# A change to a kernel

A Trainium2 kernel in raw Bass for eight cores. Each change is traced through the code before it is run; then its result is given, and at the end why.

## The reference

~~~python
import numpy as np
import jax
import jax.numpy as jnp
def _softmax(x, axis=-1):
    return jax.nn.softmax(x, axis=axis)
def _gelu(x):
    return jax.nn.gelu(x, approximate=True)
def _silu(x):
    return jax.nn.silu(x)
def _sigmoid(x):
    return jax.nn.sigmoid(x)
def _layernorm(x, axis=-1, eps=1e-5):
    m = jnp.mean(x, axis=axis, keepdims=True)
    v = jnp.var(x, axis=axis, keepdims=True)
    return (x - m) / jnp.sqrt(v + eps)
def _scatter_add(tgt, idx, src, axis=0):
    return tgt.at[idx].add(src)
def _segment_sum(src, seg, n):
    return jax.ops.segment_sum(src, seg, n)
kernel_name = 'mk_sandwich_d1_jaxref_1024_4b3356'
def setup_inputs(seed: int = 0):
    np.random.seed(seed)
    _w = jnp.asarray
    def _L0_attn_setup():
        import jax, jax.numpy as jnp
        import numpy as np
        B, S, D = (4, 2048, 1024)
        key = jax.random.key(seed)
        ks = jax.random.split(key, 7)
        s = 1.0 / np.sqrt(D)
        return {'x': jax.random.normal(ks[0], (B, S, D), dtype=jnp.float32), 'Wq': jax.random.normal(ks[1], (D, D), dtype=jnp.float32) * s, 'bq': jnp.zeros((D,), dtype=jnp.float32), 'Wk': jax.random.normal(ks[2], (D, D), dtype=jnp.float32) * s, 'bk': jnp.zeros((D,), dtype=jnp.float32), 'Wv': jax.random.normal(ks[3], (D, D), dtype=jnp.float32) * s, 'bv': jnp.zeros((D,), dtype=jnp.float32)}
    _L0_attn_in = _L0_attn_setup()
    def _L0_ffn_setup():
        import jax, jax.numpy as jnp
        import numpy as np
        from jax import lax
        DIM = 1024
        N_EXPERTS = 16
        TOPK = 4
        N_GROUPS = 4
        TOPK_GROUPS = 2
        ROUTE_SCALE = 1.0
        INTER = 512
        SHARED_INTER = 2 * INTER
        def _gate(x, gate_w):
            T = x.shape[0]
            logits = x @ gate_w.T
            scores = jax.nn.softmax(logits.astype(jnp.float32), axis=-1)
            original_scores = scores
            g = scores.reshape(T, N_GROUPS, N_EXPERTS // N_GROUPS)
            group_scores = g.max(axis=-1)
            _, gidx = lax.top_k(group_scores, TOPK_GROUPS)
            gmask = jnp.zeros_like(group_scores).at[jnp.arange(T)[:, None], gidx].set(1.0)
            masked = (g * gmask[..., None]).reshape(T, N_EXPERTS)
            _, indices = lax.top_k(masked, TOPK)
            weights = jnp.take_along_axis(original_scores, indices, axis=1)
            weights = weights * ROUTE_SCALE
            return (weights.astype(x.dtype), indices)
        key = jax.random.key(seed)
        ks = jax.random.split(key, 8)
        s = lambda fan_in: 1.0 / np.sqrt(fan_in)
        return {'x': jax.random.normal(ks[0], (2, 1024, DIM), dtype=jnp.float32), 'gate_w': jax.random.normal(ks[1], (N_EXPERTS, DIM), dtype=jnp.float32) * s(DIM), 'w1': jax.random.normal(ks[2], (N_EXPERTS, DIM, INTER), dtype=jnp.float32) * s(DIM), 'w2': jax.random.normal(ks[3], (N_EXPERTS, INTER, DIM), dtype=jnp.float32) * s(INTER), 'w3': jax.random.normal(ks[4], (N_EXPERTS, DIM, INTER), dtype=jnp.float32) * s(DIM), 'ws1': jax.random.normal(ks[5], (DIM, SHARED_INTER), dtype=jnp.float32) * s(DIM), 'ws2': jax.random.normal(ks[6], (SHARED_INTER, DIM), dtype=jnp.float32) * s(SHARED_INTER), 'ws3': jax.random.normal(ks[7], (DIM, SHARED_INTER), dtype=jnp.float32) * s(DIM)}
    _L0_ffn_in = _L0_ffn_setup()
    _d = {
        "L0_attn_x": _L0_attn_in["x"],
        "L0_attn_Wq": _L0_attn_in["Wq"],
        "L0_attn_bq": _L0_attn_in["bq"],
        "L0_attn_Wk": _L0_attn_in["Wk"],
        "L0_attn_bk": _L0_attn_in["bk"],
        "L0_attn_Wv": _L0_attn_in["Wv"],
        "L0_attn_bv": _L0_attn_in["bv"],
        "L0_ffn_gate_w": _L0_ffn_in["gate_w"],
        "L0_ffn_w1": _L0_ffn_in["w1"],
        "L0_ffn_w2": _L0_ffn_in["w2"],
        "L0_ffn_w3": _L0_ffn_in["w3"],
        "L0_ffn_ws1": _L0_ffn_in["ws1"],
        "L0_ffn_ws2": _L0_ffn_in["ws2"],
        "L0_ffn_ws3": _L0_ffn_in["ws3"],
    }
    _x0 = _d["L0_attn_x"]
    _d["L0_attn_x"] = jax.random.normal(jax.random.fold_in(jax.random.key(seed), 1), (16, 2048, 1024), dtype=_x0.dtype)
    del _x0
    return _d
def reference(L0_attn_x, L0_attn_Wq, L0_attn_bq, L0_attn_Wk, L0_attn_bk, L0_attn_Wv, L0_attn_bv, L0_ffn_gate_w, L0_ffn_w1, L0_ffn_w2, L0_ffn_w3, L0_ffn_ws1, L0_ffn_ws2, L0_ffn_ws3):
    def _L0_attn_ref(x, Wq, bq, Wk, bk, Wv, bv):
        import jax, jax.numpy as jnp
        import numpy as np
        B, S, D = (4, 2048, 1024)
        q = jnp.einsum('bsd,ed->bse', x, Wq) + bq
        k = jnp.einsum('bsd,ed->bse', x, Wk) + bk
        v = jnp.einsum('bsd,ed->bse', x, Wv) + bv
        d_k = k.shape[-1]
        scores = jnp.einsum('bqd,bkd->bqk', q, k) / jnp.sqrt(jnp.float32(d_k))
        weights = jax.nn.softmax(scores, axis=-1)
        out = jnp.einsum('bqk,bqd->bkd', weights, v)
        return out
    def _L0_ffn_ref(x, gate_w, w1, w2, w3, ws1, ws2, ws3):
        import jax, jax.numpy as jnp
        import numpy as np
        from jax import lax
        DIM = 1024
        N_EXPERTS = 16
        TOPK = 4
        N_GROUPS = 4
        TOPK_GROUPS = 2
        ROUTE_SCALE = 1.0
        INTER = 512
        SHARED_INTER = 2 * INTER
        def _gate(x, gate_w):
            T = x.shape[0]
            logits = x @ gate_w.T
            scores = jax.nn.softmax(logits.astype(jnp.float32), axis=-1)
            original_scores = scores
            g = scores.reshape(T, N_GROUPS, N_EXPERTS // N_GROUPS)
            group_scores = g.max(axis=-1)
            _, gidx = lax.top_k(group_scores, TOPK_GROUPS)
            gmask = jnp.zeros_like(group_scores).at[jnp.arange(T)[:, None], gidx].set(1.0)
            masked = (g * gmask[..., None]).reshape(T, N_EXPERTS)
            _, indices = lax.top_k(masked, TOPK)
            weights = jnp.take_along_axis(original_scores, indices, axis=1)
            weights = weights * ROUTE_SCALE
            return (weights.astype(x.dtype), indices)
        shape = x.shape
        xt = x.reshape(-1, DIM)
        T = xt.shape[0]
        weights, indices = _gate(xt, gate_w)
        c = jnp.zeros((T, N_EXPERTS), dtype=xt.dtype)
        c = c.at[jnp.arange(T)[:, None], indices].add(weights)
        h1 = jnp.einsum('td,edi->tei', xt, w1)
        h3 = jnp.einsum('td,edi->tei', xt, w3)
        a = jax.nn.silu(h1) * h3
        y = jnp.einsum('tei,eid,te->td', a, w2, c)
        z = jax.nn.silu(xt @ ws1) * (xt @ ws3) @ ws2
        return (y + z).reshape(shape)
    x = L0_attn_x
    x = x + _layernorm(_L0_attn_ref(_layernorm(x, axis=-1), L0_attn_Wq, L0_attn_bq, L0_attn_Wk, L0_attn_bk, L0_attn_Wv, L0_attn_bv), axis=-1)
    x = x + _layernorm(_L0_ffn_ref(_layernorm(x, axis=-1), L0_ffn_gate_w, L0_ffn_w1, L0_ffn_w2, L0_ffn_w3, L0_ffn_ws1, L0_ffn_ws2, L0_ffn_ws3), axis=-1)
    return x
~~~

## The kernel

This version passes the check below. Parts that the changes do not touch are left out, as marked.

~~~python
import numpy as np
import contextlib
import concourse.bass as bass
import concourse.mybir as mybir
# ... lines 5 to 10 stand in the diff
ALU = mybir.AluOpType
AX = mybir.AxisListType
P = 128
D = 1024
DS = D // P
INTER = 512
NEXP = 16
TOPK = 4
EPS = 1e-5
NCORES = 8
NB = 2
S = 2048
TT = S // P
NT = NB * TT
NTOK = NB * S
CH = 512
# ... lines 27 to 36 stand in the diff
HALVES = [1 if kind == "R" else 2 for kind, _ in UNITS]
H0 = [sum(HALVES[:n]) for n in range(NU)]
PAIRS = []
# ... lines 40 to 44 left out
COMB = [2 * blk + q for _, blk, _ in PAIRS for q in range(2)]
def roots_at(p):
    turn, _, kind = PAIRS[p]
# ... lines 48 to 52 left out
        self.eng = eng
        self.sem = sem
        self.n = 0
    def after(self, instruction):
        instruction.then_inc(self.sem, 1)
        self.n += 1
        self.eng.wait_ge(self.sem, self.n)
def y_bank(n, q, dh):
    c = 4 * n + 2 * q + dh
    return 5 + c % 2 if n < NA else 4 + c % 3
# ... lines 63 to 68 left out
def build():
# ... lines 70 to 78 left out
    w1 = nc.dram_tensor("w1", [NEXP, D, INTER], F32, kind="ExternalInput").ap()
    w2 = nc.dram_tensor("w2", [NEXP, INTER, D], F32, kind="ExternalInput").ap()
    w3 = nc.dram_tensor("w3", [NEXP, D, INTER], F32, kind="ExternalInput").ap()
    ws1 = nc.dram_tensor("ws1", [D, 2 * INTER], F32, kind="ExternalInput").ap()
    ws2 = nc.dram_tensor("ws2", [2 * INTER, D], F32, kind="ExternalInput").ap()
# ... lines 84 to 92 stand in the diff
    with contextlib.ExitStack() as ctx:
# ... lines 94 to 96 left out
        identb = sb("identb", P, BF16)
# ... lines 98 to 103 left out
        pcol = sb("pcol", 1, F32)
        iota16 = sb("iota16", NEXP, F32)
# ... lines 106 to 110 left out
        Sc = sb("Sc", NT * NEXP, F32)
# ... lines 112 to 116 left out
        RA = sb("RA", 16384, F32)
        RV = sb("RV", 16384, BF16)
        RG = sb("RG", 8192, F32)
        RX = sb("RX", 16384, BF16)
        RM = sb("RM", 8192, BF16)
        RT_ = sb("RT", 8192, BF16)
        PS = ent(nc.psum_tensor("PS", [P, 4096], F32))
        def sem(name):
            return ent(nc.semaphore(name))
        def ring(name, n):
            return [sem(f"{name}{i}") for i in range(n)]
        d_small, d_wv, d_wq, d_wk = sem("d_small"), sem("d_wv"), sem("d_wq"), sem("d_wk")
        d_x0, d_x1 = ring("d_x0", 4), ring("d_x1", 2)
# ... lines 130 to 147 stand in the diff
        Wv_b, Wq_b, Wk_b = RAb[:, 0:8192], RAb[:, 8192:16384], RAb[:, 16384:24576]
# ... lines 149 to 157 left out
        xn2b = [RGb[:, 14336 + i * 1024:14336 + (i + 1) * 1024] for i in range(2)]
        gtmp = RA[:, 14336:16384]
# ... lines 160 to 170 left out
        RVf = RV[:].bitcast(F32)
        eq = [RV[:, k * 512:(k + 1) * 512] for k in range(4)]
# ... lines 173 to 176 left out
        ptmp = RVf[:, 2816:3328]
        smask = RVf[:, 3328:3840]
        cmp79 = RVf[:, 3840:3840 + RT * NEXP]
        o_ = 3840 + RT * NEXP
        posf = RVf[:, o_:o_ + 128]
        pdf = RVf[:, o_ + 128:o_ + 256]
        pmf = RVf[:, o_ + 256:o_ + 384]
        pdi = RVf[:, o_ + 384:o_ + 512].bitcast(I32)
        n_e = RVf[:, o_ + 512:o_ + 528]
        t_e = RVf[:, o_ + 528:o_ + 544]
# ... lines 187 to 208 stand in the diff
        SW1, SW3, SW2 = RX[:, 0:8192], RX[:, 8192:16384], RM
        W1, W3, W2 = RAb[:, 0:4096], RAb[:, 4096:8192], RAb[:, 8192:12288]
# ... lines 211 to 221 stand in the diff
            return PS[:, i * 512:(i + 1) * 512].bitcast(BF16)
        def rows(t, i, n=P):
            return t[i * n:(i + 1) * n, :]
        def blocks(ap, a):
            return ap.rearrange("p (a t) -> p a t", a=a)
        def col(ap, i):
            return ap[:, i:i + 1]
# ... lines 229 to 234 left out
        def mrstd(s):
            return lnm[:, 4 * s + 3:4 * s + 4]
# ... lines 237 to 249 left out
        def y_evicted(eng, n, q, dh):
# ... lines 251 to 255 left out
            elif kind == "R":
                eng.wait_ge(v_y, 2 * i + q + 1)
            else:
                eng.wait_ge(v_z, 4 * (n - FIRST_B) + 2 * q + dh + 1)
        def xg_landed(eng, n):
# ... lines 261 to 269 stand in the diff
            q.dma_start(out=RA[0:DS, 13312:13312 + P], in_=bkd).then_inc(d_small, 16)
            q.dma_start(out=RA[0:NEXP, 14336:14336 + D], in_=gate_w).then_inc(d_small, 16)
            q.dma_start(out=bvr[:], in_=bvd.to_broadcast([P, D])).then_inc(d_small, 16)
            q.wait_ge(t_setup, 1)
            for gti in range(TT):
                if gti >= 4:
                    q.wait_ge(v_n1, gti - 3)
                q.dma_start(out=xs(gti), in_=rows(x_in, gti)).then_inc(d_x0[gti % 4], 16)
            q.wait_ge(v_r, TT)
            for gti in (TT, TT + 1):
                q.dma_start(out=xs(gti), in_=rows(x_in, gti)).then_inc(d_x1[gti % 2], 16)
            def load_residual(i):
# ... lines 282 to 289 stand in the diff
                for kb in range(TT):
                    i = b * TT + kb
                    q.wait_ge(v_x1, i + 1)
                    q.dma_start(out=rows(x1d, i), in_=xr[i % 4]).then_inc(d_x1s[i % 4], 16)
# ... lines 294 to 296 left out
                    if kb >= 1:
                        store_xn2(i - 1)
                        if kb + 3 < TT:
                            q.wait_ge(s_xn2, i)
                            q.wait_ge(d_x1s[(i - 1) % 4], 16 * ((i - 1) // 4 + 1))
                            load_residual(i + 3)
                    if b == 1 and kb == 3:
                        q.wait_ge(t_V, NT)
                        for k in range(2):
# ... lines 306 to 368 stand in the diff
                                in_=W[512 * h:512 * h + 512, :].rearrange("(a p) d -> p a d", p=P)).then_inc(landed, 16)
            g.memset(identb[:], 0.0)
# ... lines 371 to 380 left out
            def convert(k):
# ... lines 382 to 384 left out
                src, dst, na = ((w1, wb1, 8), (w3, wb3, 8), (w2, wb2, 4))[piece]
# ... lines 386 to 393 left out
            for b in range(NB):
# ... lines 395 to 401 left out
                if b == 1:
                    g.wait_ge(v_n1, NT)
                    g.memset(Lt, 1.0)
# ... lines 405 to 410 stand in the diff
                    g.wait_ge(t_G, 2 * NCH * DS)
                    for W, dst, na in ((ws1, SW1, 8), (ws3, SW3, 8), (ws2, SW2, 8)):
# ... lines 413 to 416 left out
                for kb in range(TT):
                    i = b * TT + kb
                    g.wait_ge(s_xn2, i + 1)
                    if i >= 2:
                        g.wait_ge(d_xns[kb % 2], 16 * (i // 2))
                    g.tensor_copy(xn2b[kb % 2], tb[kb % 2]).then_inc(g_xb, 1)
# ... lines 423 to 428 stand in the diff
                                     bounds_check=last_w, oob_is_err=False).then_inc(landed, 16)
# ... lines 430 to 445 stand in the diff
            load_w(W3, wb3, 0, d_w3)
            load_w(W2, wb2, 0, d_w2)
            gather_x(NA + 2)
            for i in range(RT):
                n = NA + i
                if i + 1 < RT:
# ... lines 452 to 457 stand in the diff
                    gather_x(n + 3)
# ... lines 459 to 485 stand in the diff
            t.wait_ge(g_const, 1)
# ... lines 487 to 652 left out
            def unit_T(n, q):
                kind, i = UNITS[n]
                xg_landed(t, n)
                if n == 0 and q == 0:
                    t.wait_ge(s_xnT, NT)
# ... lines 658 to 664 stand in the diff
                hh = H0[n] + hf
                if kind == "R":
                    t.wait_ge(d_w1 if first else d_w3, 16 * (i + 1))
# ... lines 668 to 687 left out
            def down(n):
# ... lines 689 to 694 left out
                for q in range(2):
                    for dh in range(2):
# ... lines 697 to 703 left out
                        for a in range(na):
                            ins = t.matmul(bank(y_bank(n, q, dh)), ab[n % 2][:, a * 256 + q * P:a * 256 + (q + 1) * P],
                                           W[:, a * D + dh * 512:a * D + (dh + 1) * 512],
                                           start=(a == 0), stop=(a == na - 1))
                        ins.then_inc(t_y, 1)
# ... lines 709 to 724 stand in the diff
                if n >= 1:
                    down(n - 1)
# ... lines 727 to 737 stand in the diff
                        t.wait_ge(v_mm, 1)
                        t.wait_ge(g_late, 1)
                        t.wait_ge(s_xfT, NT)
                        t.matmul(bank(4), Lt, Mm, start=True, stop=True).then_inc(t_p1, 1)
                    hidden(n, 1, False)
                    if n == 1:
                        t.wait_ge(v_p1, 1)
# ... lines 745 to 755 stand in the diff
        @block.scalar
        def _(s):
            s.wait_ge(t_setup, 1)
            s.copy(bqk[:], bank(7)[:, 0:16])
            s.copy(gwT[:], bank(7)[:, 16:144]).then_inc(s_setup, 1)
# ... lines 761 to 772 left out
            def take_G(b):
                for cc in range(NCH):
                    for j in range(DS):
# ... lines 776 to 786 left out
                        s.activation(GT[:, j * S + cc * CH:j * S + (cc + 1) * CH], bank(4 + k % 2), AF.Identity,
                                     bias=col(bG, j), scale=1.0).then_inc(s_G, 1)
            def soft(b):
                for qb in range(TT):
# ... lines 791 to 794 left out
                    s.activation(Ab[:, qb * S:(qb + 1) * S], bank(4 * (qb % 2), 4), AF.Exp,
                                 bias=col(smx, 8 + i % 2), scale=ISQ, accum_out=col(smx, 4 + i % 2)).then_inc(s_exp, 1)
# ... lines 797 to 866 left out
            def silus(n, hf):
                hh = H0[n] + hf
                for j in range(2):
                    s.wait_ge(t_h1, 2 * hh + j + 1)
                    if hh >= 2:
                        s.wait_ge(v_mul, 2 * (hh - 2) + j + 1)
                    s.activation(silu[hh % 2][:, j * 512:(j + 1) * 512], bank(j), AF.Silu).then_inc(s_silu, 1)
            def take_y(n):
                kind, i = UNITS[n]
                for q in range(2):
# ... lines 877 to 885 stand in the diff
                    if roots_at(p) == (n, half):
                        sd(6 + c % 4, (v_stc, c + 2), s_sdc, 2)
                for p in range(len(PAIRS)):
# ... lines 889 to 895 stand in the diff
            for n in range(NU):
                if n + 1 < NU and n != NA - 1:
# ... lines 898 to 923 left out
        def _(v):
            own = Chain(v, v_own)
            def stats(slot, src, done):
                v.bn_stats(lnb[:, 12 * slot:12 * slot + 6], src[:, 0:512])
                own.after(v.bn_stats(lnb[:, 12 * slot + 6:12 * slot + 12], src[:, 512:1024]))
                v.bn_aggr(lnm[:, 4 * slot:4 * slot + 2], lnb[:, 12 * slot:12 * slot + 12]).then_inc(done, 1)
# ... lines 930 to 1104 left out
            def slots(tt):
                if tt == 0:
                    v.wait_ge(t_gm, NT)
                    for k in range(4):
# ... lines 1109 to 1145 stand in the diff
                    v.wait_ge(t_h3, 2 * hh + j + 1)
# ... lines 1147 to 1149 left out
                    v.tensor_tensor(out=ab[n % 2][:, hf * 1024 + j * 512:hf * 1024 + (j + 1) * 512],
                                    in0=silu[hh % 2][:, j * 512:(j + 1) * 512], in1=bank(2 + j), op=ALU.mult).then_inc(v_mul, 1)
            def take_y(n):
# ... lines 1153 to 1188 stand in the diff
                    own.after(inverse(6 + c % 4, (s_sdc, pair + 1)))
                    v.tensor_tensor(out=mrstd(6 + c % 4), in0=mrstd(6 + c % 4), in1=col(nma, COMB[c]),
                                    op=ALU.subtract).then_inc(v_mc, 1)
# ... lines 1192 to 1226 left out
            for n in range(NA):
                muls(n, 0)
                if n == 1:
# ... lines 1230 to 1254 stand in the diff
            take_y(FIRST_B - 1)
            for n in range(FIRST_B, NU + 1):
# ... lines 1257 to 1300 left out
~~~

## The check

Each version is built for the chip and then run in the instruction-level simulator with its race detector on. The run must end, and the outputs must be finite and agree with the reference within bounds. A version can fail by a data race, a semaphore race, a deadlock, NaN or inf, wrong values, a read of memory that it has not written, or a refusal by the build. The simulator fills memory that was never written with NaN and refuses most reads of bytes that still belong to an earlier tile.

## Change 1, to the kernel above

~~~diff
--- before.py
+++ after.py
@@ -5,6 +5,7 @@
 from concourse.bass_utils import run_bass_kernel_spmd
 F32 = mybir.dt.float32
 BF16 = mybir.dt.bfloat16
+F16 = mybir.dt.float16
 I32 = mybir.dt.int32
 U32 = mybir.dt.uint32
 AF = mybir.ActivationFunctionType
@@ -27,10 +28,12 @@
 NCH = S // CH
 ISQ = 1.0 / 32.0
 FAR = 4096
+XC = D + 2 * NEXP
+RS = 6
 RT = (NTOK * TOPK - 256) // 256 + NEXP
 NI = 2 * RT
 NBLK = NTOK // 256
-NA = 4
+NA = 6
 UNITS = [("A", k) for k in range(NA)] + [("R", i) for i in range(RT)] + [("B", k) for k in range(NA, NBLK)]
 NU = len(UNITS)
 FIRST_B = NA + RT
@@ -84,9 +87,8 @@
     ws3 = nc.dram_tensor("ws3", [D, 2 * INTER], F32, kind="ExternalInput").ap()
     out_t = nc.dram_tensor("out", [NTOK, D], F32, kind="ExternalOutput").ap()
     x1d = nc.dram_tensor("x1d", [NTOK, D], F32, kind="Internal").ap()
-    xn2d = nc.dram_tensor("xn2d", [NTOK, D], BF16, kind="Internal").ap()
-    zd = nc.dram_tensor("zd", [NA * 256, D], F32, kind="Internal").ap()
-    yd = nc.dram_tensor("yd", [RT * 256, D], F32, kind="Internal").ap()
+    xn2d = nc.dram_tensor("xn2d", [NTOK, XC // 2], F32, kind="Internal").ap()
+    zd = nc.dram_tensor("zd", [NTOK, D], F32, kind="Internal").ap()
     wb1 = nc.dram_tensor("wb1", [NEXP * P, 4096], BF16, kind="Internal").ap()
     wb3 = nc.dram_tensor("wb3", [NEXP * P, 4096], BF16, kind="Internal").ap()
     wb2 = nc.dram_tensor("wb2", [NEXP * P, 4096], BF16, kind="Internal").ap()
@@ -130,18 +132,19 @@
         d_xr, d_x1s, d_xns = ring("d_xr", 4), ring("d_x1s", 4), ring("d_xns", 2)
         d_cast, d_sw = ring("d_cast", 4), sem("d_sw")
         d_xs, d_xg, d_w1, d_w3, d_w2 = ring("d_xs", 3), ring("d_xg", 3), sem("d_w1"), sem("d_w3"), sem("d_w2")
-        d_y, d_yg, d_x1l, d_z, d_out = ring("d_y", 4), ring("d_yg", 2), ring("d_x1l", 4), ring("d_z", 4), ring("d_out", 4)
+        d_y, d_x1l, d_z, d_out = ring("d_y", 4), ring("d_x1l", 8), ring("d_z", 8), ring("d_out", 8)
+        d_zero, d_pb, d_add = sem("d_zero"), sem("d_pb"), ring("d_add", 4)
         t_setup, t_wvT, t_T, t_V, t_u, t_b, t_M, t_G = [sem("t_" + n) for n in ("setup", "wvT", "T", "V", "u", "b", "M", "G")]
         t_sc, t_av, t_gt, t_gm = [sem("t_" + n) for n in ("sc", "av", "gt", "gm")]
         t_x, t_h1, t_h3, t_y, t_p1, t_tot, t_oh = [sem("t_" + n) for n in ("x", "h1", "h3", "y", "p1", "tot", "oh")]
         v_own, v_bq, v_bG, v_st1, v_n1, v_r, v_V = [sem("v_" + n) for n in ("own", "bq", "bG", "st1", "n1", "r", "V")]
         v_nb, v_vs, v_sta, v_x1, v_stb, v_mb = [sem("v_" + n) for n in ("nb", "vs", "sta", "x1", "stb", "mb")]
         v_lmax, v_ek, v_mm, v_p1, v_pos, v_I, v_idx = [sem("v_" + n) for n in ("lmax", "ek", "mm", "p1", "pos", "I", "idx")]
-        v_mul, v_y, v_z, v_c, v_stc, v_mc = [sem("v_" + n) for n in ("mul", "y", "z", "c", "stc", "mc")]
+        v_mul, v_y, v_z, v_w, v_stc, v_mc = [sem("v_" + n) for n in ("mul", "y", "z", "w", "stc", "mc")]
         s_setup, s_wvT, s_sd1, s_xnT, s_u, s_M, s_G, s_exp = [sem("s_" + n) for n in ("setup", "wvT", "sd1", "xnT", "u", "M", "G", "exp")]
         s_sda, s_sdb, s_xn2, s_xfT, s_lg, s_lexp = [sem("s_" + n) for n in ("sda", "sdb", "xn2", "xfT", "lg", "lexp")]
         s_xT, s_silu, s_y, s_sdc, s_nrm = [sem("s_" + n) for n in ("xT", "silu", "y", "sdc", "nrm")]
-        g_own, g_const, g_xb, g_late, g_o = [sem("g_" + n) for n in ("own", "const", "xb", "late", "o")]
+        g_own, g_const, g_xb, g_late, g_zero, g_o = [sem("g_" + n) for n in ("own", "const", "xb", "late", "zero", "o")]
         block = ent(nc.Block())
         RAb = RA[:].bitcast(BF16)
         RGb = RG[:].bitcast(BF16)
@@ -187,22 +190,22 @@
         end_e = RVf[:, o_ + 544:o_ + 560]
         st_e = RVf[:, o_ + 560:o_ + 576]
         one_e = RVf[:, o_ + 576:o_ + 592]
-        eti = RVf[:, o_ + 592:o_ + 592 + RT]
         wif = RVf[:, o_ + 672:o_ + 672 + RT]
         lof = RVf[:, o_ + 752:o_ + 752 + NI]
-        o_ = 2 * (o_ + 912)
-        Jb = [RV[:, o_ + i * 512:o_ + (i + 1) * 512] for i in range(2)]
-        o_ += 1024
-        Ieq = RV[:, o_:o_ + 4 * NI]
-        o_ += 4 * NI
-        I2 = [RGb[:, i * 8 * NI:(i + 1) * 8 * NI] for i in range(2)]
+        los = RVf[:, o_ + 912:o_ + 912 + NI]
+        loz = RVf[:, o_ + 1072:o_ + 1072 + NI]
+        o_ = 2 * (o_ + 1232)
+        Jb = [RGb[:, i * 512:(i + 1) * 512].bitcast(F16) for i in range(RS)]
+        I2 = [RGb[:, RS * 512 + i * 4 * NI:RS * 512 + (i + 1) * 4 * NI].bitcast(F16) for i in range(RS)]
+        zeros = RG[:, 7168:8192]
         assert o_ <= 16384
         XNBf = XNB[:].bitcast(F32)
         iota158 = XNBf[:, 0:NI]
         iotai = XNBf[:, 160:160 + NI].bitcast(I32)
         Lt = XNB[:, 640:768]
         onesb = XNB[:, 768:896]
-        w4 = XNBf[:, 448:576]
+        iotah = XNBf[:, 448:448 + NI // 2].bitcast(F16)
+        tv = XNBf[:, 528:528 + NT]
         posi = XNBf[:, 576:704].bitcast(I32)
         lidx = XNBf[:, 704:704 + NI].bitcast(I32)
         widx = XNBf[:, 864:864 + RT].bitcast(I32)
@@ -211,11 +214,16 @@
         silu = [RA[:, 6144 + i * 1024:6144 + (i + 1) * 1024] for i in range(2)]
         ab = [RAb[:, 16384 + i * 2048:16384 + (i + 1) * 2048] for i in range(2)]
         Y = [RA[:, 10240 + i * 1024:10240 + (i + 1) * 1024] for i in range(4)]
-        Xg = [RT_[:, i * 2048:(i + 1) * 2048] for i in range(3)]
+        Xg = [RT_[:, i * 2 * XC:(i + 1) * 2 * XC] for i in range(3)]
         XT = [XS[:].bitcast(BF16)[:, i * 2048:(i + 1) * 2048] for i in range(2)]
-        yg = [RVf[:, 0:4096], RVf[:, 4096:8192]]
-        acc = [RG[:, i * 1024:(i + 1) * 1024] for i in range(4)]
-        x1l = [RG[:, 4096 + i * 1024:4096 + (i + 1) * 1024] for i in range(4)]
+        oh = gtmp[:, 0:RT * NEXP]
+        wsl = gtmp[:, RT * NEXP:RT * NEXP + NI]
+        eti = gtmp[:, RT * NEXP + 160:RT * NEXP + 160 + RT]
+        picked = [gtmp[:, RT * NEXP + 240 + i * NEXP:RT * NEXP + 240 + (i + 1) * NEXP] for i in range(4)]
+        acc = [RG[:, i * 1024:(i + 1) * 1024] for i in range(8)]
+        x1l = [RVf[:, i * 1024:(i + 1) * 1024] for i in range(8)]
+        def chance(n, h):
+            return Xg[n % 3][:, h * XC + D:(h + 1) * XC].bitcast(F32)
         def bank(i, w=1):
             return PS[:, i * 512:(i + w) * 512]
         def bankb(i):
@@ -261,9 +269,19 @@
             routed = UNITS[n][0] == "R"
             turns = [m for m in range(n % 3, n + 1, 3) if (UNITS[m][0] == "R") == routed]
             eng.wait_ge((d_xg if routed else d_xs)[n % 3], 32 * len(turns))
-        def all_stored(eng):
-            for i in range(4):
-                eng.wait_ge(d_y[i], 16 * len([m for m in range(2 * FIRST_B) if m % 4 == i]))
+        def y_free(eng, m):
+            j = m - 2 * NA
+            if j >= 4:
+                eng.wait_ge(d_add[j % 4], 16 * (j // 4))
+            elif m >= 4:
+                eng.wait_ge(d_y[m % 4], 16 * (m // 4))
+        def front_stored(eng):
+            for k in range(4):
+                eng.wait_ge(d_y[k], 16 * len(range(k, 2 * NA, 4)))
+            eng.wait_ge(d_zero, 16 * (NT - 2 * NA))
+        def all_added(eng):
+            for k in range(4):
+                eng.wait_ge(d_add[k], 16 * len(range(k, NI, 4)))
         @block.sync
         def _(q):
             q.dma_start(out=RA[0:DS, 12288:12288 + P], in_=bqd).then_inc(d_small, 16)
@@ -282,8 +300,15 @@
                 q.dma_start(out=xr[i % 4], in_=rows(x_in, i)).then_inc(d_xr[i % 4], 16)
             def store_xn2(i):
                 q.wait_ge(g_xb, i + 1)
-                q.dma_start(out=rows(xn2d, i), in_=xn2b[i % 2]).then_inc(d_xns[i % 2], 16)
+                q.dma_start(out=rows(xn2d, i)[:, 0:D // 2], in_=xn2b[i % 2].bitcast(F32)).then_inc(d_xns[i % 2], 16)
+            def store_chances(b):
+                q.wait_ge(v_ek, b + 1)
+                q.dma_start(out=xn2d[b * S:(b + 1) * S, D // 2:XC // 2].rearrange("(t p) c -> p t c", p=P),
+                            in_=Sc[:, b * 256:(b + 1) * 256].rearrange("p (t c) -> p t c", t=TT)
+                            ).then_inc(d_pb, 16)
             for b in range(NB):
+                if b == 1:
+                    store_chances(0)
                 q.wait_ge(t_sc, (b + 1) * TT)
                 for kb in range(4):
                     load_residual(b * TT + kb)
@@ -306,63 +331,66 @@
                             q.wait_ge(d_xns[k], 16 * (TT // 2))
                         for n in range(3):
                             for h in range(2):
-                                q.dma_start(out=Xg[n][:, h * D:(h + 1) * D],
-                                            in_=rows(xn2d, 2 * n + h)).then_inc(d_xs[n], 16)
+                                q.dma_start(out=Xg[n][:, h * XC:h * XC + D].bitcast(F32),
+                                            in_=rows(xn2d, 2 * n + h)[:, 0:D // 2]).then_inc(d_xs[n], 16)
                 store_xn2(b * TT + TT - 1)
             def load_rows(n):
                 q.wait_ge(t_x, 2 * (n - 3) + 2)
                 for k in range(2):
                     q.wait_ge(d_xns[k], 16 * (NT // 2))
                 for h in range(2):
-                    q.dma_start(out=Xg[n % 3][:, h * D:(h + 1) * D],
-                                in_=rows(xn2d, 2 * UNITS[n][1] + h)).then_inc(d_xs[n % 3], 16)
+                    q.dma_start(out=Xg[n % 3][:, h * XC:h * XC + D].bitcast(F32),
+                                in_=rows(xn2d, 2 * UNITS[n][1] + h)[:, 0:D // 2]).then_inc(d_xs[n % 3], 16)
             def store_y(n):
-                kind, i = UNITS[n]
                 for h in range(2):
                     m = 2 * n + h
-                    if kind == "A":
-                        q.wait_ge(s_y, 4 * n + 2 * h + 2)
-                        dst = rows(zd, 2 * i + h)
-                    else:
-                        q.wait_ge(s_y, 4 * NA + 2 * i + h + 1)
-                        q.wait_ge(v_y, 2 * i + h + 1)
-                        dst = rows(yd, 2 * i + h)
-                    q.dma_start(out=dst, in_=Y[m % 4]).then_inc(d_y[m % 4], 16)
-            for n in range(FIRST_B):
-                if 3 <= n + 2 < NA or n + 2 >= FIRST_B:
+                    q.wait_ge(s_y, 4 * n + 2 * h + 2)
+                    q.dma_start(out=rows(zd, m), in_=Y[m % 4]).then_inc(d_y[m % 4], 16)
+            def load_x1(c):
+                q.dma_start(out=x1l[c % 8], in_=rows(x1d, COMB[c])).then_inc(d_x1l[c % 8], 16)
+            def load_sum(c):
+                q.dma_start(out=acc[c % 8], in_=rows(zd, COMB[c])).then_inc(d_z[c % 8], 16)
+            q.wait_ge(g_zero, 1)
+            for m in range(2 * NA, NT):
+                q.dma_start(out=rows(zd, m), in_=zeros).then_inc(d_zero, 16)
+            for n in range(NA):
+                if n + 2 >= 3 and n + 2 < NA:
                     load_rows(n + 2)
                 if n >= 1:
                     store_y(n - 1)
-            store_y(FIRST_B - 1)
-            def finish(pair):
-                for h in range(2):
-                    c = 2 * pair + h
-                    q.wait_ge(g_o, c + 1)
-                    q.dma_start(out=rows(out_t, COMB[c]), in_=x1l[c % 4]).then_inc(d_out[c % 4], 16)
-            all_stored(q)
-            loaded = FIRST_B + 2
+                if n == 1:
+                    store_chances(1)
+            store_y(NA - 1)
+            q.wait_ge(v_idx, 1)
+            for k in range(4):
+                q.wait_ge(d_x1s[k], 16 * (NT // 4))
+            for c in range(8):
+                load_x1(c)
+            loaded = FIRST_B
+            while loaded < FIRST_B + 3:
+                load_rows(loaded)
+                loaded += 1
+            all_added(q)
+            for c in range(8):
+                load_sum(c)
             for pair, (n, blk, kind) in enumerate(PAIRS):
-                while loaded < min(n + 3, NU):
+                while loaded < min(n + 5, NU):
                     load_rows(loaded)
                     loaded += 1
-                for h in range(2):
-                    c = 2 * pair + h
-                    if c >= 4:
-                        q.wait_ge(d_out[c % 4], 16 * (c // 4))
-                    q.dma_start(out=x1l[c % 4], in_=rows(x1d, COMB[c])).then_inc(d_x1l[c % 4], 16)
-                    if kind == "A":
-                        if c >= 4:
-                            q.wait_ge(g_o, c - 3)
-                        q.dma_start(out=acc[c % 4], in_=rows(zd, COMB[c])).then_inc(d_z[c % 4], 16)
-                if pair >= 1:
-                    finish(pair - 1)
-            finish(len(PAIRS) - 1)
-            for i in range(4):
-                q.wait_ge(d_out[i], 16 * NT // 4)
+                for c in (2 * pair, 2 * pair + 1):
+                    q.wait_ge(g_o, c + 1)
+                    q.dma_start(out=rows(out_t, COMB[c]), in_=x1l[c % 8]).then_inc(d_out[c % 8], 16)
+                    if c + 8 < NT:
+                        load_sum(c + 8)
+                    if c >= 3 and c + 5 < NT:
+                        q.wait_ge(d_out[(c - 3) % 8], 16 * ((c - 3) // 8 + 1))
+                        load_x1(c + 5)
+            for i in range(8):
+                q.wait_ge(d_out[i], 16 * NT // 8)
         @block.gpsimd
         def _(g):
             own = Chain(g, g_own)
-            last_w, last_x, last_y = g.to_reg(NEXP * P - 1), g.to_reg(NTOK - 1), g.to_reg(RT * 256 - 1)
+            last_w, last_x = g.to_reg(NEXP * P - 1), g.to_reg(NTOK - 1)
             for W, dst, landed in ((Wq, Wq_b, d_wq), (Wk, Wk_b, d_wk), (Wv, Wv_b, d_wv)):
                 for h in range(2):
                     g.dma_start(out=blocks(dst, DS)[:, 4 * h:4 * h + 4, :],
@@ -405,6 +433,10 @@
                     g.memset(onesb, 1.0)
                     own.after(g.iota(iotai, pattern=[[1, NI]], base=0, channel_multiplier=0))
                     g.tensor_copy(iota158, iotai)
+                    own.after(g.tensor_copy(iotah, iotai))
+                    g.iota(iotai[:, 0:TT], pattern=[[P, TT]], base=1, channel_multiplier=1)
+                    own.after(g.iota(iotai[:, TT:NT], pattern=[[-P, TT]], base=-1, channel_multiplier=-1))
+                    g.tensor_copy(tv, iotai[:, 0:NT])
                     g.affine_select(out=Lt, in_=Lt, compare_op=ALU.is_gt, fill=0.0, base=0,
                                     pattern=[[1, P]], channel_multiplier=-1).then_inc(g_late, 1)
                     g.wait_ge(t_sc, NT)
@@ -423,6 +455,9 @@
                     if b == 0 and kb in (1, 4, 7, 10, 13, 15):
                         convert(next(turns))
             assert next(turns, None) is None
+            for k in range(2):
+                g.wait_ge(d_xns[k], 16 * (NT // 2))
+            g.memset(zeros, 0.0).then_inc(g_zero, 1)
             def load_w(dst, src, i, landed):
                 g.indirect_dma_start(out=dst, out_offset=None, in_=src,
                                      in_offset=bass.IndirectOffsetOnAxis(ap=col(widx, i), axis=0),
@@ -430,16 +465,29 @@
             def gather_x(n):
                 i = UNITS[n][1]
                 g.wait_ge(t_x, 2 * (n - 3) + 2)
+                if i >= 3:
+                    g.wait_ge(v_w, i - 1)
                 for h in range(2):
-                    g.indirect_dma_start(out=Xg[n % 3][:, h * D:(h + 1) * D], out_offset=None, in_=xn2d,
+                    g.indirect_dma_start(out=Xg[n % 3][:, h * XC:(h + 1) * XC].bitcast(F32), out_offset=None, in_=xn2d,
                                          in_offset=bass.IndirectOffsetOnAxis(ap=col(lidx, 2 * i + h), axis=0),
                                          bounds_check=last_x, oob_is_err=False).then_inc(d_xg[n % 3], 16)
             g.wait_ge(v_idx, 1)
             for k in range(4):
                 g.wait_ge(d_cast[k], 16 * 3 * NEXP // 4)
-            for k in range(2):
-                g.wait_ge(d_xns[k], 16 * (NT // 2))
+            g.wait_ge(d_pb, 32)
             g.wait_ge(t_av, NT)
+            def add_y(i, h):
+                m = 2 * (NA + i) + h
+                g.wait_ge(s_y, 4 * NA + 2 * i + h + 1)
+                g.wait_ge(v_y, 2 * i + h + 1)
+                j = 2 * i + h
+                if j >= 1:
+                    g.wait_ge(d_add[(j - 1) % 4], 16 * ((j - 1) // 4 + 1))
+                else:
+                    front_stored(g)
+                g.indirect_dma_start(out=zd, out_offset=bass.IndirectOffsetOnAxis(ap=col(lidx, 2 * i + h), axis=0),
+                                     in_=Y[m % 4], in_offset=None, bounds_check=last_x, oob_is_err=False,
+                                     compute_op=ALU.add).then_inc(d_add[j % 4], 16)
             gather_x(NA)
             load_w(W1, wb1, 0, d_w1)
             gather_x(NA + 1)
@@ -452,6 +500,7 @@
                     g.wait_ge(t_h1, 2 * (H0[n] + 1))
                     load_w(W1, wb1, i + 1, d_w1)
                 if i >= 1:
+                    add_y(i - 1, 0)
                     g.wait_ge(t_y, 4 * n)
                     load_w(W2, wb2, i, d_w2)
                 if i + 3 < RT:
@@ -459,27 +508,14 @@
                 if i + 1 < RT:
                     g.wait_ge(t_h3, 2 * (H0[n] + 1))
                     load_w(W3, wb3, i + 1, d_w3)
-            all_stored(g)
-            g.wait_ge(v_idx, 2)
-            def gather_y(c):
-                if c >= 2:
-                    g.wait_ge(v_c, c - 1)
-                for k in range(TOPK):
-                    g.indirect_dma_start(out=yg[c % 2][:, k * D:(k + 1) * D], out_offset=None, in_=yd,
-                                         in_offset=bass.IndirectOffsetOnAxis(ap=col(posi, 4 * COMB[c] + k), axis=0),
-                                         bounds_check=last_y, oob_is_err=False).then_inc(d_yg[c % 2], 16)
-            def add_x1(c):
+                if i >= 1:
+                    add_y(i - 1, 1)
+            add_y(RT - 1, 0)
+            add_y(RT - 1, 1)
+            for c in range(NT):
                 g.wait_ge(s_nrm, c + 1)
-                g.wait_ge(d_x1l[c % 4], 16 * (c // 4 + 1))
-                g.tensor_tensor(out=x1l[c % 4], in0=acc[c % 4], in1=x1l[c % 4], op=ALU.add).then_inc(g_o, 1)
-            for pair in range(len(PAIRS)):
-                gather_y(2 * pair)
-                gather_y(2 * pair + 1)
-                if pair >= 2:
-                    add_x1(2 * pair - 4)
-                    add_x1(2 * pair - 3)
-            for c in range(NT - 4, NT):
-                add_x1(c)
+                g.wait_ge(d_x1l[c % 8], 16 * (c // 8 + 1))
+                g.tensor_tensor(out=x1l[c % 8], in0=acc[c % 8], in1=x1l[c % 8], op=ALU.add).then_inc(g_o, 1)
         @block.tensor
         def _(t):
             t.wait_ge(d_small, 64)
@@ -658,7 +694,7 @@
                 if 2 * n + q >= 1:
                     t.wait_ge(s_xT, 2 * n + q)
                 for a in range(DS):
-                    ins = t.transpose(bankb(7)[:, a * P:(a + 1) * P], Xg[n % 3][:, q * D + a * P:q * D + (a + 1) * P], identb[:])
+                    ins = t.transpose(bankb(7)[:, a * P:(a + 1) * P], Xg[n % 3][:, q * XC + a * P:q * XC + (a + 1) * P], identb[:])
                 ins.then_inc(t_x, 1)
             def hidden(n, hf, first):
                 kind, i = UNITS[n]
@@ -709,16 +745,21 @@
             def slots(tt):
                 t.wait_ge(v_I, tt + 1)
                 for k in range(4):
-                    ins = t.matmul(bank(4)[:, 0:2 * NI], Jb[tt % 2][:, k * P:(k + 1) * P],
-                                   I2[tt % 2][:, k * 2 * NI:(k + 1) * 2 * NI],
+                    ins = t.matmul(bank(4)[:, 0:NI], Jb[tt % RS][:, k * P:(k + 1) * P],
+                                   I2[tt % RS][:, k * NI:(k + 1) * NI],
                                    start=(tt == 0 and k == 0), stop=(tt == NT - 1 and k == 3))
                 ins.then_inc(t_oh, 1)
+            def slot_run(first, count):
+                for tt in range(first, first + count):
+                    slots(tt)
             unit_T(0, 0)
             unit_T(0, 1)
             for n in range(NU):
                 if n + 1 < NU and n != NA - 1:
                     unit_T(n + 1, 0)
                 hidden(n, 0, True)
+                if n in (3, 4):
+                    slot_run(16 * n - 44, 4)
                 if n == 0:
                     gate_T(30)
                     gate_mm(29)
@@ -727,11 +768,15 @@
                 if n + 1 < NU and n != NA - 1:
                     unit_T(n + 1, 1)
                 hidden(n, 0, False)
+                if n in (3, 4):
+                    slot_run(16 * n - 40, 4)
                 if n == 0:
                     gate_T(31)
                     gate_mm(30)
                 if HALVES[n] == 2:
                     hidden(n, 1, True)
+                    if n in (3, 4):
+                        slot_run(16 * n - 36, 4)
                     if n == 0:
                         gate_mm(31)
                     if n == 1:
@@ -745,11 +790,10 @@
                         t.matmul(bank(4), onesb, Mm, start=True, stop=True).then_inc(t_tot, 1)
                 if n == 2:
                     t.wait_ge(v_pos, 1)
-                    for tt in range(8):
-                        slots(tt)
+                    slot_run(0, 4)
+                if n == 3:
+                    slot_run(16, 4)
                 if n == NA - 1:
-                    for tt in range(8, NT):
-                        slots(tt)
                     unit_T(n + 1, 0)
                     unit_T(n + 1, 1)
             down(NU - 1)
@@ -877,9 +921,13 @@
                     m = 2 * n + q
                     for dh in range(2 if kind == "A" else 1):
                         s.wait_ge(t_y, 4 * n + 2 * q + dh + 1)
-                        if m >= 4:
-                            s.wait_ge(d_y[m % 4], 16 * (m // 4))
-                        s.copy(Y[m % 4][:, dh * 512:(dh + 1) * 512], bank(y_bank(n, q, dh))).then_inc(s_y, 1)
+                        y_free(s, m)
+                        if kind == "A":
+                            s.copy(Y[m % 4][:, dh * 512:(dh + 1) * 512], bank(y_bank(n, q, dh))).then_inc(s_y, 1)
+                        else:
+                            s.wait_ge(v_w, i + 2)
+                            s.activation(Y[m % 4][:, 0:512], bank(y_bank(n, q, 0)), AF.Copy,
+                                         scale=col(wsl, 2 * i + q)).then_inc(s_y, 1)
             def combined(n, half):
                 for p in range(len(PAIRS)):
                     c = 2 * p
@@ -889,7 +937,7 @@
                     if norm_at(p) == (n, half):
                         for c in (2 * p, 2 * p + 1):
                             s.wait_ge(v_mc, c + 1)
-                            s.activation(acc[c % 4], acc[c % 4], AF.Identity, bias=mrstd(6 + c % 4),
+                            s.activation(acc[c % 8], acc[c % 8], AF.Identity, bias=mrstd(6 + c % 4),
                                          scale=rstd(6 + c % 4)).then_inc(s_nrm, 1)
             take_XT(0, 0)
             take_XT(0, 1)
@@ -1109,37 +1157,41 @@
                         v.wait_ge(d_x1s[k], 16 * (NT // 4))
                     for k in range(2):
                         v.wait_ge(d_xns[k], 16 * (NT // 2))
-                ie = Ieq.rearrange("p (k i) -> p k i", k=4)
-                i2 = I2[tt % 2].rearrange("p (k c i) -> p k c i", k=4, c=2)
-                if tt >= 1:
-                    v.wait_ge(v_I, tt)
-                own.after(v.tensor_tensor(out=ie, in0=iota158.rearrange("p (o i) -> p o i", o=1).to_broadcast([P, 4, NI]),
-                                          in1=pdf[:, 4 * tt:4 * tt + 4].rearrange("p (k o) -> p k o", o=1)
-                                          .to_broadcast([P, 4, NI]), op=ALU.is_equal))
-                if tt >= 2:
-                    v.wait_ge(t_oh, tt - 1)
-                v.tensor_tensor(out=Jb[tt % 2].rearrange("p (k j) -> p k j", k=4),
-                                in0=iota158[:, 0:P].rearrange("p (o j) -> p o j", o=1).to_broadcast([P, 4, P]),
-                                in1=pmf[:, 4 * tt:4 * tt + 4].rearrange("p (k o) -> p k o", o=1).to_broadcast([P, 4, P]),
-                                op=ALU.is_equal)
-                v.tensor_scalar(out=i2[:, :, 0, :], in0=ie, scalar1=col(pcol, 0), scalar2=None, op0=ALU.mult)
-                v.tensor_scalar(out=i2[:, :, 1, :], in0=ie, scalar1=float(tt), scalar2=None, op0=ALU.mult).then_inc(v_I, 1)
+                if tt >= RS:
+                    v.wait_ge(t_oh, tt - RS + 1)
+                for k in range(4):
+                    c = 4 * tt + k
+                    v.tensor_scalar(out=Jb[tt % RS][:, k * P:(k + 1) * P], in0=iotah[:, 0:P], scalar1=col(pmf, c),
+                                    scalar2=None, op0=ALU.is_equal)
+                    ins = v.tensor_scalar(out=I2[tt % RS][:, k * NI:(k + 1) * NI], in0=iotah, scalar1=col(pdf, c),
+                                          scalar2=col(tv, tt), op0=ALU.is_equal, op1=ALU.mult)
+                ins.then_inc(v_I, 1)
+            def slot_run(first, count):
+                for tt in range(first, first + count):
+                    slots(tt)
             def lists():
+                found = bank(4)[:, 0:NI]
                 v.wait_ge(t_oh, NT)
-                own.after(v.tensor_copy(lof, bank(4)[:, 0:NI]))
-                v.scalar_tensor_tensor(out=lidx, in0=bank(4)[:, NI:2 * NI], scalar=float(P), in1=lof,
-                                       op0=ALU.mult, op1=ALU.add).then_inc(v_idx, 1)
-            def weights():
-                wf = w4.rearrange("p (t k) -> p k t", k=4)
-                for k in range(4):
-                    own.after(v.tensor_tensor(out=ptmp.rearrange(e_t, e=NEXP), in0=eq[k].rearrange(e_t, e=NEXP),
-                                              in1=Sc[:].rearrange("p (t e) -> p e t", e=NEXP), op=ALU.mult))
-                    ins = v.tensor_reduce(out=wf[:, k:k + 1, :].rearrange("p o t -> p (o t)"),
-                                          in_=ptmp.rearrange("p (e t) -> p t e", e=NEXP), axis=AX.X, op=ALU.add)
-                    if k < 3:
-                        own.after(ins)
-                ins.then_inc(v_idx, 1)
-                v.wait_ge(v_idx, 2)
+                own.after(v.tensor_copy(lof, found))
+                v.tensor_scalar(out=los, in0=lof, scalar1=0.0, scalar2=float(S), op0=ALU.is_lt, op1=ALU.mult)
+                own.after(v.tensor_scalar(out=loz, in0=lof, scalar1=0.0, scalar2=float(2 * FAR), op0=ALU.is_equal, op1=ALU.mult))
+                own.after(v.scalar_tensor_tensor(out=los, in0=los, scalar=-1.0, in1=loz, op0=ALU.add, op1=ALU.add))
+                own.after(v.scalar_tensor_tensor(out=lof, in0=lof, scalar=-1.0, in1=lof, op0=ALU.mult, op1=ALU.max))
+                own.after(v.tensor_tensor(out=los, in0=los, in1=lof, op=ALU.add))
+                v.tensor_copy(lidx, los).then_inc(v_idx, 1)
+            def chosen():
+                v.tensor_tensor(out=oh.rearrange("p (i e) -> p i e", e=NEXP),
+                                in0=eti.rearrange("p (i o) -> p i o", o=1).to_broadcast([P, RT, NEXP]),
+                                in1=iota16[:].rearrange("p (o e) -> p o e", o=1).to_broadcast([P, RT, NEXP]),
+                                op=ALU.is_equal).then_inc(v_w, 1)
+                v.wait_ge(v_w, 1)
+            def pick(i):
+                xg_landed(v, NA + i)
+                for h in range(2):
+                    ins = v.scalar_tensor_tensor(out=picked[(2 * i + h) % 4], in0=chance(NA + i, h), scalar=1.0,
+                                                 in1=oh[:, i * NEXP:(i + 1) * NEXP], op0=ALU.mult, op1=ALU.mult,
+                                                 accum_out=col(wsl, 2 * i + h))
+                ins.then_inc(v_w, 1)
             def muls(n, hf):
                 hh = H0[n] + hf
                 for j in range(2):
@@ -1153,36 +1205,25 @@
                 for q in range(2):
                     m = 2 * n + q
                     v.wait_ge(t_y, 4 * n + 2 * q + 2)
-                    v.wait_ge(d_y[m % 4], 16 * (m // 4))
-                    v.tensor_copy(Y[m % 4][:, 512:1024], bank(y_bank(n, q, 1))).then_inc(v_y, 1)
-            def wk(c, k):
-                return col(w4, 4 * COMB[c] + k)
+                    y_free(v, m)
+                    v.wait_ge(v_w, n - NA + 2)
+                    v.tensor_scalar(out=Y[m % 4][:, 512:1024], in0=bank(y_bank(n, q, 1)), scalar1=col(wsl, m - 2 * NA),
+                                    scalar2=None, op0=ALU.mult).then_inc(v_y, 1)
             def combine_first(c, n):
-                kind, i = UNITS[n]
-                a, y = acc[c % 4], yg[c % 2]
-                v.wait_ge(d_yg[c % 2], 64 * (c // 2 + 1))
-                if c >= 4:
-                    v.wait_ge(g_o, c - 3)
-                if kind == "A":
-                    v.wait_ge(d_z[c % 4], 16 * len([k for k in range(c + 1) if k % 4 == c % 4 and PAIRS[k // 2][2] == "A"]))
-                    own.after(v.scalar_tensor_tensor(out=a, in0=y[:, 0:D], scalar=wk(c, 0), in1=a, op0=ALU.mult, op1=ALU.add))
-                else:
+                a = acc[c % 8]
+                v.wait_ge(d_z[c % 8], 16 * (c // 8 + 1))
+                if UNITS[n][0] == "B":
                     for dh in range(2):
                         hs = slice(dh * 512, (dh + 1) * 512)
                         v.wait_ge(t_y, 4 * n + 2 * (c % 2) + dh + 1)
-                        v.scalar_tensor_tensor(out=a[:, hs], in0=y[:, hs], scalar=wk(c, 0), in1=bank(y_bank(n, c % 2, dh)),
-                                               op0=ALU.mult, op1=ALU.add).then_inc(v_z, 1)
+                        v.tensor_tensor(out=a[:, hs], in0=a[:, hs], in1=bank(y_bank(n, c % 2, dh)),
+                                        op=ALU.add).then_inc(v_z, 1)
             def combine_rest(c, n):
-                a, y = acc[c % 4], yg[c % 2]
                 if UNITS[n][0] == "B":
                     v.wait_ge(v_z, 4 * (n - FIRST_B) + 2 * (c % 2) + 2)
-                for k in (1, 2):
-                    own.after(v.scalar_tensor_tensor(out=a, in0=y[:, k * D:(k + 1) * D], scalar=wk(c, k), in1=a,
-                                                     op0=ALU.mult, op1=ALU.add))
-                v.scalar_tensor_tensor(out=a, in0=y[:, 3 * D:4 * D], scalar=wk(c, 3), in1=a,
-                                       op0=ALU.mult, op1=ALU.add).then_inc(v_c, 1)
-                v.wait_ge(v_c, c + 1)
-                stats(6 + c % 4, a, v_stc)
+                if c >= 4:
+                    v.wait_ge(s_nrm, c - 3)
+                stats(6 + c % 4, acc[c % 8], v_stc)
             def combine_inverse(pair):
                 for h in range(2):
                     c = 2 * pair + h
@@ -1230,25 +1271,22 @@
                     members()
                 if n == 2:
                     owners()
-                    for tt in range(4):
-                        slots(tt)
+                    slot_run(0, 4)
                 if n == 3:
-                    for tt in range(10, 20):
-                        slots(tt)
+                    slot_run(12, 8)
+                if n == 4:
+                    slot_run(28, 4)
+                    lists()
+                    chosen()
                 muls(n, 1)
                 if n == 0:
                     choose(1)
                 if n == 1:
                     places()
-                if n == 2:
-                    for tt in range(4, 10):
-                        slots(tt)
-                if n == 3:
-                    for tt in range(20, NT):
-                        slots(tt)
-            lists()
-            weights()
+                if n in (2, 3):
+                    slot_run(16 * n - 28, 8)
             for n in range(NA, FIRST_B):
+                pick(n - NA)
                 if n > NA:
                     take_y(n - 1)
                 muls(n, 0)
~~~

### Trace

1. Hunks in order.
- Constants: F16, `XC = 1056`, `RS = 6`, `NA = 6`. With RT = 79, NI = 158, units are 6 A, 79 R, 10 B: NU = 95, FIRST_B = 85.
- DRAM: `xn2d` rows become 528 fp32 (512 of packed bf16, 16 chances); `zd` covers all tokens; `yd` is gone.
- Semaphores: `d_yg`, `v_c` leave; `d_zero`, `d_pb`, `d_add`, `v_w`, `g_zero` arrive; three rings grow to 8.
- SBUF: `Jb`, `I2`, `zeros` in RG; `los`, `loz` in RV; `iotah`, `tv` in XNB; `oh`, `wsl`, `eti`, `picked` in gtmp; `acc` is all RG, `x1l` all RV.
- Sync: chance stores, zero fill, new final loads. GpSimd: `tv`, `add_y`, no `gather_y`.
- Tensor: bank 4 width NI, new slot schedule. Scalar and Vector: Y scaled by `wsl`, new `lists`, `pick`, shorter combine.

2. Extents. RV: `o_` = 5104, plus 1232 is 6336 fp32, doubled 12672, within 16384. RG: Jb ends at 3072 bf16, I2 at 3072 + 6·632 = 6864, before `zeros` at bf16 14336. XNB: `iotah` 448–527, `tv` 528–560, `posi` at 576. gtmp: `oh` ends 1264, `wsl` 1422, `eti` 1424–1503, `picked` 1504–1568 of 2048. Xg ends at 6336 of 8192. Nothing printed overlaps while live. The semaphores grow by 17, and the printed names total about 140, below the 256 on the core, of which some are reserved.

3. Slot values. The two iotas give `tv` = 1..2048 for tt < 16, and −1..−2048 after. Is fp16 enough? Integers to 2048 are exact in it. `lists`: +v gives v−1; −v gives 2048−1+v; zero gives 8191, above `last_x` = 4095, so it is skipped. The in-place `los` and `lof` updates each follow an `own.after`. `iotai` is rewritten only after `own.after(g.tensor_copy(iotah, iotai))`. Vector reaches `tv` through Tensor's `t.wait_ge(g_late, 1)` and the p1 result. These values are right.

4. Ring of six: can it lock? Vector makes 0–3 (n=2, mid), 4–11 (n=2, end), 12–19, 20–27, 28–31. Tensor consumes 0–3 at the end of n=2; 4–7, 8–11, 12–15, 16–19 in n=3; 20–23, 24–27, 28–31 in n=4. First trips: `slots(6)` waits `t_oh` 1, available once Tensor has used slot 0. Middle: slot 11 waits 6; Tensor passes 4–7 because Vector's 4–7 need only `t_oh` 2. Slots 12–15 come after `muls(3,0)`, whose hidden half Tensor issued before its `slot_run(12,4)`; slot 15 needs 10. Slot 27 needs 22, given by 20–23 in n=4. Last: slot 31 needs 26, given by 24–27. Then `lists` waits 32, which Tensor reaches before `hidden(4,1,False)`. No cycle.

5. Bank 4 is held open from n=2 to n=4. A outputs use `5 + c % 2`, transposes bank 7, hidden 0–3. Unit 6 starts with c=24, bank 4, but its W2 was loaded after `v_idx`, hence after `found` was read. At c=25 bank 5's prior user is c=22. The eviction lines are left out.

6. Chances in DRAM. `store_chances(0)` waits `v_ek` 1 ahead of batch 1's loads; where `choose(0)` stands is left out, so a lock there is neither shown nor excluded. Both stores add to `d_pb`, and the gathers wait 32 as well as `d_xns` 256. The written columns are disjoint from the A loads.

7. `pick`: who writes the chance columns? Of the loads into `Xg` only gathers do; A loads fill 0:D. For rows skipped in units 6–8 the columns would keep old bytes of `RT_`. Expert 0 needs 768 tokens to fill those three; 16384 choices over 16 experts average 1024, so those units should be full if expert 0 comes first. Even a NaN there would reach only a Y row whose scatter index is 8191 and is dropped. Reuse: `gather_x` waits `v_w` i−1; pick(i−3) brings the count to i−1. Exact.

8. `wsl` readers wait `v_w` i+2, which is pick(i). Scalar's Copy takes a per-partition scale; the ScalarE page of the Trainium skill permits scale as a `[128,1]` operand. `accum_out` must sum the 16 products; the code shows no other reduction operator, and the Trainium skill does not say what this builder's default is.

9. Scatter-add. The DMA page of the Trainium skill warns that repeated indices in one accumulate, or two accumulates in flight, lose additions. Within one half-unit the tokens belong to one expert and are distinct. Between DMAs, j waits `16 * ((j - 1) // 4 + 1)` on j−1: j=1 waits 16, j=80 waits 320 on ring 3, j=157 waits 640 on ring 0. The first waits `front_stored`: 48 on each `d_y`, 320 on `d_zero`, matching 12 stores and 20 fills. It is issued from GpSimd, the queue where that page allows accumulation.

10. Y reuse. m=12..15 waits `d_y` 48; m=16 (j=4) waits `d_add[0]` 16, the add of j=0. m%4 equals j%4 as 12 divides by 4.

11. GpSimd cycle? Iteration i waits first hidden, then add_y(i−1,0), which needs `take_y(n-1)`. Vector runs pick(i) first; its gather went out at iteration i−3. `take_y` needs adds of unit n−3, done in iteration i−2. `t_y` 4n needs down(n−1), whose banks are freed by Scalar and Vector. Then gather n+3 needs pick(i). It advances; the last adds follow `take_y(FIRST_B - 1)`.

12. Tail. `all_added` expects 40, 40, 39, 39 adds, total 158. It covers `zeros` transitively before `acc[7]`. `x1l` loads wait `v_idx`, after the last printed RV read. At c, `load_sum(c+8)` follows `g_o` c+1, and `load_x1(c+5)` waits the output of c−3, the same slot. Load of unit 89 at turn 85 needs unit 86 transposed, which Tensor does in iteration 85. `combine_rest` waits `s_nrm` c−3 before reusing stats slot c%4; the dropped `g_o` wait is replaced by that and by `d_z`. PAIRS' construction for six A blocks and ten B is left out.

13. Weighing. No printed line fails. The riskiest new access is the accumulate into `zd`, closed by `g.wait_ge(d_add[(j - 1) % 4], ...)` and `front_stored(g)`. Remaining doubt lies in the unseen place of `choose(0)`, PAIRS under NA = 6, and the accumulator's reduction. Forecast: the version passes; if not, a hang is the likeliest.

Verdict before the run: it passes the check (chance of passing: 75 in 100).

### Result

The version passed the check. It also gave the right result on a Trainium2 chip.

## Why change 1 passed

A near version produced NaN or inf:

~~~text
NonfiniteError: Sc has 116 nan elements, 0.177001953125%
~~~

From that version to this one (the hunks that bear on the fault; 6 others are left out):

~~~diff
--- before.py
+++ after.py
@@ -88,5 +88,5 @@
     out_t = nc.dram_tensor("out", [NTOK, D], F32, kind="ExternalOutput").ap()
     x1d = nc.dram_tensor("x1d", [NTOK, D], F32, kind="Internal").ap()
-    xn2d = nc.dram_tensor("xn2d", [NTOK, XC], BF16, kind="Internal").ap()
+    xn2d = nc.dram_tensor("xn2d", [NTOK, XC // 2], F32, kind="Internal").ap()
     zd = nc.dram_tensor("zd", [NTOK, D], F32, kind="Internal").ap()
     wb1 = nc.dram_tensor("wb1", [NEXP * P, 4096], BF16, kind="Internal").ap()
@@ -291,9 +301,9 @@
             def store_xn2(i):
                 q.wait_ge(g_xb, i + 1)
-                q.dma_start(out=rows(xn2d, i)[:, 0:D], in_=xn2b[i % 2]).then_inc(d_xns[i % 2], 16)
+                q.dma_start(out=rows(xn2d, i)[:, 0:D // 2], in_=xn2b[i % 2].bitcast(F32)).then_inc(d_xns[i % 2], 16)
             def store_chances(b):
                 q.wait_ge(v_ek, b + 1)
-                q.dma_start(out=xn2d[b * S:(b + 1) * S, D:XC].rearrange("(t p) c -> p t c", p=P),
-                            in_=Sc[:, b * 256:(b + 1) * 256].bitcast(BF16).rearrange("p (t c) -> p t c", t=TT)
+                q.dma_start(out=xn2d[b * S:(b + 1) * S, D // 2:XC // 2].rearrange("(t p) c -> p t c", p=P),
+                            in_=Sc[:, b * 256:(b + 1) * 256].rearrange("p (t c) -> p t c", t=TT)
                             ).then_inc(d_pb, 16)
             for b in range(NB):
@@ -322,6 +332,6 @@
                         for n in range(3):
                             for h in range(2):
-                                q.dma_start(out=Xg[n][:, h * XC:h * XC + D],
-                                            in_=rows(xn2d, 2 * n + h)[:, 0:D]).then_inc(d_xs[n], 16)
+                                q.dma_start(out=Xg[n][:, h * XC:h * XC + D].bitcast(F32),
+                                            in_=rows(xn2d, 2 * n + h)[:, 0:D // 2]).then_inc(d_xs[n], 16)
                 store_xn2(b * TT + TT - 1)
             def load_rows(n):
@@ -330,6 +340,6 @@
                     q.wait_ge(d_xns[k], 16 * (NT // 2))
                 for h in range(2):
-                    q.dma_start(out=Xg[n % 3][:, h * XC:h * XC + D],
-                                in_=rows(xn2d, 2 * UNITS[n][1] + h)[:, 0:D]).then_inc(d_xs[n % 3], 16)
+                    q.dma_start(out=Xg[n % 3][:, h * XC:h * XC + D].bitcast(F32),
+                                in_=rows(xn2d, 2 * UNITS[n][1] + h)[:, 0:D // 2]).then_inc(d_xs[n % 3], 16)
             def store_y(n):
                 for h in range(2):
@@ -460,5 +469,5 @@
                     g.wait_ge(v_w, i - 1)
                 for h in range(2):
-                    g.indirect_dma_start(out=Xg[n % 3][:, h * XC:(h + 1) * XC], out_offset=None, in_=xn2d,
+                    g.indirect_dma_start(out=Xg[n % 3][:, h * XC:(h + 1) * XC].bitcast(F32), out_offset=None, in_=xn2d,
                                          in_offset=bass.IndirectOffsetOnAxis(ap=col(lidx, 2 * i + h), axis=0),
                                          bounds_check=last_x, oob_is_err=False).then_inc(d_xg[n % 3], 16)
@@ -1167,5 +1175,5 @@
                 own.after(v.tensor_copy(lof, found))
                 v.tensor_scalar(out=los, in0=lof, scalar1=0.0, scalar2=float(S), op0=ALU.is_lt, op1=ALU.mult)
-                own.after(v.tensor_scalar(out=loz, in0=lof, scalar1=0.0, scalar2=float(FAR), op0=ALU.is_equal, op1=ALU.mult))
+                own.after(v.tensor_scalar(out=loz, in0=lof, scalar1=0.0, scalar2=float(2 * FAR), op0=ALU.is_equal, op1=ALU.mult))
                 own.after(v.scalar_tensor_tensor(out=los, in0=los, scalar=-1.0, in1=loz, op0=ALU.add, op1=ALU.add))
                 own.after(v.scalar_tensor_tensor(out=lof, in0=lof, scalar=-1.0, in1=lof, op0=ALU.mult, op1=ALU.max))
~~~

The easiest break was carrying fp32 chances and bf16 activations in one `xn2d` row. The near version declared the row BF16 and stored `Sc[:, b * 256:(b + 1) * 256].bitcast(BF16)`. That view has 128 x 512 = 65536 elements, and 116 / 65536 = 0.177%, the message's figure. The whole of `Sc` in fp32 has 65536 elements too, so the total alone does not tell the two apart; the number of NaNs does. Half of them are low halves of fp32 words. About 1 in 256 of 32768 such halves, 128, would have an all-ones exponent, which fits 116. The version that passed stores `Sc` in fp32 without the error, so the view made the NaNs.

The row is now F32, and `Sc` is stored undisguised. The bf16 pairs travel as `xn2b[i % 2].bitcast(F32)`; the exponent comes from the upper bf16, so finite values stay finite. The gather and loads use the same F32 view. The rule, that a DMA operand is tested for finiteness in the dtype of its view, is read from the message's count and from the pass with the F32 view. A copy with equal dtypes should move the same bytes on a chip; the near version was not run there.

The near version also held `float(FAR)`. An empty slot then gave 4096 - 1 = 4095, which `last_x` admits, so padding would have repeated a row in one accumulating DMA. Here `float(2 * FAR)` gives 8191, which is dropped. The near version stopped before it reached that fault.

The trace in hindsight. The forecast was right. Steps 3 and 9 to 12 carried it: empty slots at 8191, adds chained on `d_add`, 40 + 40 + 39 + 39 = 158 adds, and Y reuse. Step 2 gave the extents, but no step asked what dtype view the chances take through DRAM, the point where the near version stopped; step 13 named the accumulate instead. The pass settles step 6 (`choose(0)`), step 8 (the accumulator's sum), step 12 (PAIRS) and step 5's eviction for this run. Step 7 rested partly on a guess that expert 0 comes first. Its fallback, that a NaN there would only reach a dropped row, was too weak: as the message about `Sc` shows, a NaN in an operand can stop the run, whether or not the result is used.

To carry over. When a DRAM row mixes fp32 and bf16 data, check which dtype each DMA views it in: fp32 words seen as bf16 pairs can show NaN to the simulator, while finite bf16 pairs seen as fp32 cannot.
